# A change to a kernel

A Trainium2 kernel in raw Bass. Each change is traced through the code before it is run; then its result is given, and at the end why.

## The kernel

This version passes the check below. Parts that the changes do not touch are left out, as marked.

~~~python
from contextlib import ExitStack
import concourse.bass as bass
from concourse import mybir
from concourse.alu_op_type import AluOpType as ALU
F32 = mybir.dt.float32
I32 = mybir.dt.int32
ACT = mybir.ActivationFunctionType
AX = mybir.AxisListType
N = 128
C = 32
G, S = 4, 32
NC = N * C
GC = G * C
BANK = 512
Q = 8
LOADS = 4
SQ = S // Q
E0, K0, H0 = 16, 8, 128
SEG = N // E0
SEGI = N // SEG
SEGT = SEGI * N
E3 = 8
# ... lines 23 to 41 left out
FAR = 1.0e30
# ... lines 43 to 64 left out
        self.name, self.s, self.at = name, {}, {}
        self.src, self.dst, self.scratch = src, dst, scratch
        self.eps, self.e2 = eps, e2
        self.ready = None
        self.function = None
        self.banks_free = []
        self.wbank = self.wcol = 0
def build(nc, x_d, par_d, row_d, mask_d, w1_d, w2_d, w2l_d, out_d):
    with ExitStack() as ctx:
        def sb(name, shape, dt=F32):
            return ctx.enter_context(nc.sbuf_tensor(name, shape, dt))
# ... lines 76 to 78 left out
        XC = sb("x_cols", [N, NC])
        Z = sb("z", [N, NC])
        SQR = sb("squares", [N, NC])
        ZT = sb("z_t", [GC, S, N])
        AB = sb("ab", [N, 2 * NC])
# ... lines 84 to 99 left out
        same16 = sb("same16", [N, SEG, E0])
        shift = sb("shift", [N, N])
        eps = sb("eps", [N, 4])
# ... lines 103 to 112 left out
        gw = sb("gw", [GC, 2, N])
        PSUM = ctx.enter_context(nc.psum_tensor("psum", [N, 8 * BANK], F32))
        def bank(b, cols=BANK, n=1):
            return PSUM[:, b * BANK:b * BANK + (n - 1) * BANK + cols]
# ... lines 117 to 133 left out
        families = {
            "norm": "sum:8 mean:8 centred:8 square:8 sumsq:8 std:8 rstd:8 z:8",
            "turn": "zt_ps:8 zt:8",
            "weights": "w_half:4 w_dve:4 w_pe:1",
            "ones": "one:8",
            "tri": "zt_ps:8 zt:8 proj:32 sig:32 gate_ps:8 gate:8 lin:32 k_ps:8 k_act:4 k_dve:4 kt_ps:8 kt:8"
                   " o_ps:8 o_sq:8 o_sum:8 o_std:8 o_rstd:8 o_rg:8 o_mul:8 xg:8 xb:8 done:8",
            "turn_x": "ps:8 act:4 dve:4",
            "rec": "w_half:2 w_dve:1 w_pe:1 wx_ps:8 wx:8 bn:4 bnc:2 bn_ps:3 std1:1 bnw:5 step_ps:56 step_y0:29 step_y1:29 edge_ps:2"
                   " edge:2 chk:3 chk_ps:1 flag:3 y_ps:8 done:8",
        }
        shared = {}
        def stage(name, kinds, own="", src=None, dst=None, scratch=None, eps=0, e2=0.0):
            L = Stage(name, src, dst, scratch, eps, e2)
            for kind in kinds.split():
                if kind not in shared:
                    shared[kind] = [0, {}]
                    for word in families[kind].split():
                        shared[kind][1][word.split(":")[0]] = sem(f"{kind}_{word.split(':')[0]}")
                before, sems = shared[kind]
                shared[kind][0] += 1
                for word in families[kind].split():
                    key, n = word.split(":")
                    L.s[key], L.at[key] = sems[key], before * int(n)
            for key in own.split():
                L.s[key], L.at[key] = sem(f"{name}_{key}"), 0
            return L
        def wait_all(eng, levels):
            for s, v in levels:
# ... lines 163 to 169 stand in the diff
        v1 = stage("V1", "turn_x", src=XC, dst=XR)
        sc = stage("SC", "norm turn", "pads w_dve w_pool conv row0 row1 kept chk chk_ps flag g_conv g_row0 g_row1"
                   " y_ps done", src=XR, eps=2, e2=0.0)
# ... lines 173 to 186 stand in the diff
        v2.ready = x_done(sc)
        r2.ready = [turned(v2)] * Q
        t3.ready = x_chunks(r2)
        f3.ready = x_chunks(t3)
        for L in (t0, t1, t3, f3):
            L.function = ACT.Sigmoid
        f0.function = ACT.Exp
        r1.banks_free = [(t1.s["o_mul"], t1.at["o_mul"] + S // 4)]
        t3.banks_free = x_done(r2)
        f3.banks_free = [(t3.s["o_mul"], t3.at["o_mul"] + S // 4)]
        def ln_parts():
            return [stats[:, k, :].rearrange("p (q s g) -> p q s g", q=Q, g=G) for k in range(4)]
        def over_c(t):
            return t.unsqueeze(3).to_broadcast([N, SQ, G, C])
        def by_block(t):
            return t[:, 0:NC].rearrange("p (s g c) -> p s g c", g=G, s=S)
        LN_STEPS = Q + 3
        def ln_dve_step(dve, L, u):
            X4 = by_block(L.src) if L is sc else blocks(L.src).rearrange("p g s c -> p s g c")
            Z4, SQ4 = by_block(Z), by_block(SQR)
            SUM, MEAN, SS, RSTD = ln_parts()
            q, before, first = u, u - 1, u - 2
            if 0 <= q < Q:
                wait_all(dve, L.ready[q])
                r = slice(SQ * q, SQ * (q + 1))
                dve.tensor_reduce(SUM[:, q], X4[:, r], AX.X, ALU.add).then_inc(L.s["sum"], 1)
            if 0 <= before < Q:
                dve.wait_ge(L.s["square"], L.at["square"] + before + 1)
                dve.tensor_reduce(SS[:, before], SQ4[:, SQ * before:SQ * (before + 1)], AX.X, ALU.add)\
                    .then_inc(L.s["sumsq"], 1)
            if 0 <= q < Q:
                dve.wait_ge(L.s["sum"], L.at["sum"] + q + 1)
                dve.tensor_scalar(MEAN[:, q], SUM[:, q], 1.0 / C, None, ALU.mult).then_inc(L.s["mean"], 1)
            if 0 <= first < Q:
                dve.wait_ge(L.s["std"], L.at["std"] + first + 1)
                dve.reciprocal(RSTD[:, first], SUM[:, first]).then_inc(L.s["rstd"], 1)
            if 0 <= q < Q:
                dve.wait_ge(L.s["mean"], L.at["mean"] + q + 1)
                dve.tensor_tensor(Z4[:, r], X4[:, r], over_c(MEAN[:, q]), ALU.subtract).then_inc(L.s["centred"], 1)
        def ln_act_step(act, L, u):
# ... lines 227 to 234 left out
            if 0 <= q < Q:
                act.wait_ge(L.s["sumsq"], L.at["sumsq"] + q + 1)
                act.activation(SUM[:, q], SS[:, q], ACT.Sqrt, bias=eps[:, L.eps:L.eps + 1],
                               scale=(1.0 + L.e2) / C).then_inc(L.s["std"], 1)
# ... lines 239 to 241 left out
            if 0 <= q < Q:
# ... lines 243 to 246 left out
                act.activation(dst, bank(q % 2), ACT.Copy).then_inc(L.s["zt"], 1)
        def ln_pool_step(pool, L, u):
            q = u - 2
            if 0 <= q < Q:
# ... lines 251 to 258 left out
                pool.tensor_tensor(Z4[:, r, :, 0:last_c], Z4[:, r, :, 0:last_c], rstd, ALU.mult).then_inc(L.s["z"], 1)
        def ln_dve(dve, L):
            for u in range(LN_STEPS):
                ln_dve_step(dve, L, u)
# ... lines 263 to 277 left out
        def turn_pe(pe, L, b, src, ps="zt_ps", act="zt_act", dve="zt_dve"):
# ... lines 279 to 283 left out
        def turn_copy(eng, L, b, dst, done, ps="zt_ps"):
            eng.wait_ge(L.s[ps], L.at[ps] + b + 1)
            if b % 2:
                eng.tensor_copy(dst, bank(b % 2)).then_inc(L.s[done], 1)
            else:
                eng.activation(dst, bank(b % 2), ACT.Copy).then_inc(L.s[done], 1)
        def block_of(t):
            return lambda s: t[:, s * GC:(s + 1) * GC]
        def turn_z_pe(pe, L, b):
            pe.wait_ge(L.s["z"], L.at["z"] + b + 1)
            if "one" in L.s:
                pe.wait_ge(L.s["one"], L.at["one"] + b + 1)
            if b >= 2:
                pe.wait_ge(L.s["zt"], L.at["zt"] + b - 1)
            for k in range(4):
                m = pe.transpose(bank(b % 2)[:, k * N:(k + 1) * N], block_of(Z)(4 * b + k), ident[:, :])
            m.then_inc(L.s["zt_ps"], 1)
        def turn_all_z_pe(pe, L):
            for b in range(S // 4):
                turn_z_pe(pe, L, b)
        def consts_pool(pool):
# ... lines 305 to 312 left out
            for k, v in enumerate((EPS_C * EPS, EPS, EPS_C)):
                pool.memset(eps[:, k:k + 1], v).then_inc(const_pool, 1)
# ... lines 315 to 317 left out
            pool.memset(gw[:, :, :], 0.0).then_inc(const_pool, 1)
        def consts_dve(dve):
            dve.wait_ge(const_pool, POOL_CONSTS)
            i3 = ident[:, :]
            dve.tensor_reduce(d32[:, :], i3.rearrange("p (g c) -> p c g", g=G), AX.X, ALU.add).then_inc(const_dve, 1)
            dve.tensor_reduce(m4[:, :], i3.rearrange("p (g c) -> p g c", g=G), AX.X, ALU.add).then_inc(const_dve, 1)
            dve.tensor_reduce(d16[:, :], i3.rearrange("p (s e) -> p e s", e=E0), AX.X, ALU.add).then_inc(const_dve, 1)
            dve.tensor_reduce(m8[:, :], i3.rearrange("p (s e) -> p s e", e=E0), AX.X, ALU.add).then_inc(const_dve, 1)
            dve.wait_ge(const_dve, 4)
            g_c = [N, G, C]
            dve.tensor_scalar(cent[:, :].rearrange("p (g c) -> p g c", g=G), m4[:, :].unsqueeze(2).to_broadcast(g_c),
                              -1.0 / C, None, ALU.mult).then_inc(const_dve, 1)
            dve.wait_ge(const_dve, 5)
            dve.tensor_tensor(cent[:, :], cent[:, :], ident[:, :], ALU.add).then_inc(const_dve, 1)
            dve.tensor_scalar(same32[:, :, :], d32[:, :].unsqueeze(1).to_broadcast(g_c), 1.0 / G, None, ALU.mult)\
                .then_inc(const_dve, 1)
            dve.tensor_copy(same16[:, :, :], d16[:, :].unsqueeze(1).to_broadcast([N, SEG, E0])).then_inc(const_dve, 1)
            dve.tensor_copy(e16[:, :, :], d16[0:E0, :].unsqueeze(1).to_broadcast([E0, SEG, E0])).then_inc(const_dve, 1)
            dve.tensor_scalar(fold[:, :].rearrange("p (g c) -> p g c", g=G), m4[:, :].unsqueeze(2).to_broadcast(g_c),
                              d32[:, C - 1:C], -1.0, ALU.mult, ALU.mult).then_inc(const_dve, 1)
            dve.wait_ge(const_dve, 10)
            dve.tensor_tensor(fold[:, :], fold[:, :], ident[:, :], ALU.add).then_inc(const_dve, 1)
# ... lines 340 to 349 left out
        def tri_weights1_dve(dve, L):
            l, sm = L.name, L.s["w_half"]
            dve.tensor_scalar(scaled[l][:, :], pcol(f"{l}_w"), pcol(f"{l}_lnw"), None, ALU.mult).then_inc(sm, 1)
            dve.tensor_scalar(wotmp[l][:, GC:], pcol(f"{l}_wo"), pcol(f"{l}_low"), None, ALU.mult).then_inc(sm, 1)
            dve.tensor_scalar(lnb_at[l][:, :], last[:, :, :].rearrange("p g c -> p (g c)"), pcol(f"{l}_lnb", C), None,
                              ALU.mult).then_inc(sm, 1)
            dve.wait_ge(sm, L.at["w_half"] + 2)
            dve.tensor_tensor(wotmp[l][:, 0:GC].rearrange("p (g c) -> p g c", g=G),
                              wotmp[l][:, GC:].unsqueeze(1).to_broadcast([GC, G, C]),
                              m4[:, :].unsqueeze(2).to_broadcast([GC, G, C]), ALU.mult).then_inc(sm, 1)
        def tri_weights2_dve(dve, L):
            l, sm = L.name, L.s["w_dve"]
            dve.wait_ge(L.s["w_pe"], L.at["w_pe"] + 1)
            w, m = by_groups(bank(L.wbank)[:, 0:5 * C], 5)
            dve.tensor_tensor(wp[l][:, :, :].rearrange("p k (g c) -> p k g c", g=G), w, m, ALU.mult).then_inc(sm, 1)
# ... lines 365 to 367 left out
        def tri_weights_pe(pe, L):
# ... lines 369 to 375 left out
            fold_biases(pe, bank(L.wbank)[:, 0:5 * C], scaled[l][:, :], prow(f"{l}_b"), lnb_at[l][:, :], pcol(f"{l}_w", C))\
                .then_inc(L.s["w_pe"], 1)
        LIN = BANK // 2
        TRI_LN = 5
        KB = [2, 3, 4, 5]
        GB = [6, 7]
        def tri_pe(pe, L):
# ... lines 383 to 406 left out
            pe.wait_ge(L.s["ab" if L is t1 else "lin"], L.at["ab" if L is t1 else "lin"] + S)
            pe.wait_ge(L.s["zt"], L.at["zt"] + S // 4)
# ... lines 409 to 445 left out
        def k_copy(eng, L, b):
            eng.wait_ge(L.s["k_ps"], L.at["k_ps"] + b + 1)
            out = Z[:, :].rearrange("p (s g c) -> p c g s", g=G, c=C)[:, 4 * b:4 * b + 4]
            src = bank(KB[b % 4]).rearrange("p (c g s) -> p c g s", c=4, g=G)
            if b % 2:
                eng.tensor_copy(out, src).then_inc(L.s["k_dve"], 1)
            else:
                eng.activation(out, src, ACT.Copy).then_inc(L.s["k_act"], 1)
        def tri_act(act, L, after):
            for b in range(S // 4):
# ... lines 456 to 462 left out
                act.activation(GATE[:, b * BANK:(b + 1) * BANK], bank(GB[b % 2]), ACT.Sigmoid).then_inc(L.s["gate"], 1)
# ... lines 464 to 473 left out
            def out_deviation(b):
                act.wait_ge(L.s["o_sum"], L.at["o_sum"] + b + 1)
                act.activation(stats[:, 0, 16 * b:16 * b + 16], stats[:, 2, 16 * b:16 * b + 16], ACT.Sqrt,
                               bias=eps[:, 1:2], scale=1.0 / C).then_inc(L.s["o_std"], 1)
            for t in range(TRI_LN + LN_STEPS if after else S // 4 + 2):
                if t < S // 4:
                    act.wait_ge(L.s["kt_ps"], L.at["kt_ps"] + t + 1)
                    act.activation(ZT[:, 4 * t:4 * t + 4, :], bank(t % 2), ACT.Copy).then_inc(L.s["kt"], 1)
# ... lines 482 to 487 left out
        def tri_dve(dve, L, after, between={}):
            to_ab = AB[:, :].rearrange("p (a c g s) -> p a g s c", a=2, c=C, g=G)
            for s in range(S):
# ... lines 491 to 501 left out
                dve.tensor_tensor(dst, lin, sig, ALU.mult).then_inc(L.s["lin"], 1)
# ... lines 503 to 512 left out
            def out_inverse(b):
                dve.wait_ge(L.s["o_std"], L.at["o_std"] + b + 1)
                dve.reciprocal(stats[:, 3, 16 * b:16 * b + 16], stats[:, 0, 16 * b:16 * b + 16]).then_inc(L.s["o_rstd"], 1)
            def out_gate(b):
                dve.wait_ge(L.s["o_rg"], L.at["o_rg"] + b + 1)
                if b >= 2:
                    dve.wait_ge(L.s["done"], L.at["done"] + b - 1)
# ... lines 520 to 531 left out
        def tri_pool(pool, L, after):
# ... lines 533 to 556 left out
            for t in range(TRI_LN + LN_STEPS if after else S // 4 + 4):
                b = t - 3
                if 0 <= b < S // 4:
                    pool.wait_ge(L.s["o_rstd"], L.at["o_rstd"] + b + 1)
                    g = GATE[:, b * BANK:(b + 1) * BANK].rearrange("p (n c) -> p n c", c=C)
                    pool.tensor_tensor(g, g, stats[:, 3, 16 * b:16 * b + 16].unsqueeze(2).to_broadcast([N, 16, C]),
                                       ALU.mult).then_inc(L.s["o_rg"], 1)
                b = t - 4
                if 0 <= b < S // 4:
                    pool.wait_ge(L.s["o_mul"], L.at["o_mul"] + b + 1)
                    pool.tensor_tensor(X4[:, :, 4 * b:4 * b + 4, :].rearrange("p g s c -> p s g c"),
                                       XB[:, b * BANK:(b + 1) * BANK].rearrange("p (s g c) -> p s g c", s=4, g=G),
                                       TMP[:, b % 2, 0:BANK].rearrange("p (s g c) -> p s g c", s=4, g=G), ALU.add)\
                        .then_inc(L.s["done"], 1)
                if after:
                    ln_pool_step(pool, after, t - TRI_LN)
        def turn_x_pe(pe, V):
            src = V.src[:, :].rearrange("p (n c) -> p c n", c=C)
            wait_all(pe, V.ready)
            for b in range(C // 4):
                if b >= 4:
                    pe.wait_ge(V.s["dve" if b % 2 else "act"], V.at["dve" if b % 2 else "act"] + b // 2 - 1)
                for k in range(4):
                    m = pe.transpose(bank(b % 4)[:, k * N:(k + 1) * N], src[:, 4 * b + k, :], ident[:, :])
                m.then_inc(V.s["ps"], 1)
        def turn_x_copy(eng, V, odd):
            dst = V.dst[:, :].rearrange("p (n c) -> p c n", c=C)
            for b in range(odd, C // 4, 2):
                eng.wait_ge(V.s["ps"], V.at["ps"] + b + 1)
                src = bank(b % 4).rearrange("p (c n) -> p c n", c=4)
                if odd:
                    eng.tensor_copy(dst[:, 4 * b:4 * b + 4, :], src).then_inc(V.s["dve"], 1)
                else:
                    eng.activation(dst[:, 4 * b:4 * b + 4, :], src, ACT.Copy).then_inc(V.s["act"], 1)
        LOG = AB[:, 0:SEGT + K0]
        REPL = AB[:, SEGT + K0:2 * (SEGT + K0)]
        PROB = SQR[:, 0:SEGT]
# ... lines 594 to 599 stand in the diff
        pool32 = sb("pool32", [N, C])
        w1 = sb("w1", [C + 1, E0, H0])
        w2 = sb("w2", [H0, E0, C])
        w2l = sb("w2l", [C, E0])
        hid = sb("hid", [N, 2, E0])
        o2 = sb("o2", [C, SEG, E0])
        outm = sb("outm", [N, SEG, C])
        def f0_weights_dve(dve):
            v = gw[:, :, :].rearrange("p q (b r e) -> p q b r e", b=G, r=2)
            for q in range(2):
                dve.tensor_tensor(v[:, q, :, q, :], pcol("gate").unsqueeze(1).to_broadcast([GC, G, E0]),
# ... lines 611 to 624 stand in the diff
                              start=True, stop=True)
            m.then_inc(L.s["cand_ps"], 1)
            pe.wait_ge(L.s["fin"], L.at["fin"] + 4)
            pe.matmul(bank(7)[:, 0:SEG * K0 + 1], e16[:, :, :], cand[:, 3, :], start=True, stop=True)\
# ... lines 629 to 637 stand in the diff
                    pe.wait_ge(L.s["wt_dve" if b % 2 else "wt_act"], L.at["wt_dve" if b % 2 else "wt_act"] + b // 2)
                for k in range(4):
# ... lines 640 to 651 stand in the diff
            pe.wait_ge(L.s["pad"], L.at["pad"] + 2)
            pe.wait_ge(par_in, PAR_LOADS)
            for e in range(E0):
                m = pe.matmul(bank(6)[:, 288 + e:289 + e], w1[:, e, :], hid[0:C + 1, 0, e:e + 1], start=True, stop=True)
            m.then_inc(L.s["h_ps"], 1)
            pe.wait_ge(L.s["h"], L.at["h"] + 1)
            for e in range(E0):
                m = pe.matmul(bank(6)[0:C, 320 + e:321 + e], w2[:, e, :], hid[:, 1, e:e + 1], start=True, stop=True)
            m.then_inc(L.s["o_ps"], 1)
            pe.wait_ge(L.s["plt"], L.at["plt"] + 2)
            pe.matmul(bank(6)[:, 352:352 + C], o2[:, :, :], ident[0:C, 0:C], start=True, stop=True).then_inc(L.s["outm_ps"], 1)
            pe.wait_ge(L.s["outm"], L.at["outm"] + 1)
            for V in (t1, t3):
                pe.wait_ge(V.s["w_dve"], V.at["w_dve"] + TRI_W)
            for b in range(SEGI // 2):
                if b >= 4:
                    pe.wait_ge(L.s["done"], L.at["done"] + b - 3)
                for k in range(2):
                    i = 2 * b + k
                    m = pe.matmul(bank(b % 4)[:, k * SEG * C:(k + 1) * SEG * C], WGT[:, i * N:(i + 1) * N],
                                  outm[:, :, :], start=True, stop=True)
                m.then_inc(L.s["y_ps"], 1)
        def f0_act(act):
            L = f0
            for b in range(4):
# ... lines 677 to 684 stand in the diff
                act.wait_ge(L.s["wt_ps"], L.at["wt_ps"] + b + 1)
                act.activation(WT[:, 4 * b:4 * b + 4, :], bank(b % 2), ACT.Copy).then_inc(L.s["wt_act"], 1)
            act.wait_ge(L.s["h_ps"], L.at["h_ps"] + 1)
            act.activation(hid[:, 1, :], bank(6)[:, 288:288 + E0], ACT.Gelu).then_inc(L.s["h"], 1)
        def f0_pool(pool):
            pool.memset(LOG[:, SEGT:], -FAR).then_inc(f0.s["pad"], 1)
            pool.wait_ge(f0.s["pad"], 1)
            pool.memset(hid[C:C + 1, 0, :], 1.0).then_inc(f0.s["pad"], 1)
# ... lines 693 to 701 stand in the diff
            dve.wait_ge(L.s["cand"], L.at["cand"] + 1)
            dve.max(cand[:, 1, 0:K0], cand[:, 0, 0:nk]).then_inc(L.s["fin"], 1)
            dve.wait_ge(L.s["fin"], L.at["fin"] + 1)
            dve.match_replace(out=cand[:, 2, 0:nk], in_to_replace=cand[:, 1, 0:K0], in_values=cand[:, 0, 0:nk],
                              imm_value=-3.0 * FAR).then_inc(L.s["fin"], 1)
            dve.wait_ge(L.s["fin"], L.at["fin"] + 2)
            dve.tensor_tensor(cand[:, 3, 0:nk], cand[:, 2, 0:nk], cand[:, 0, 0:nk], ALU.not_equal).then_inc(L.s["fin"], 1)
            dve.tensor_copy(cand[:, 3, nk:nk + 1], cand[:, 1, 0:1]).then_inc(L.s["fin"], 1)
            dve.wait_ge(L.s["mk_ps"], L.at["mk_ps"] + 1)
# ... lines 711 to 718 stand in the diff
            dve.tensor_scalar(top[:, 3, :], top[:, 1, :], -1.0, FAR, ALU.add, ALU.mult).then_inc(L.s["sel"], 1)
            dve.wait_ge(L.s["sel"], L.at["sel"] + 3)
            dve.tensor_tensor(top[:, 4, :], top[:, 2, :], top[:, 3, :], ALU.add).then_inc(L.s["sel"], 1)
            dve.wait_ge(L.s["sel"], L.at["sel"] + 4)
# ... lines 723 to 742 stand in the diff
            dve.wait_ge(L.s["plt_ps"], L.at["plt_ps"] + 1)
            dve.tensor_copy(hid[0:C, 0, :], bank(6)[0:C, 264:264 + E0]).then_inc(L.s["plt"], 1)
            dve.wait_ge(L.s["o_ps"], L.at["o_ps"] + 1)
# ... lines 746 to 752 stand in the diff
                dve.wait_ge(L.s["y_ps"], L.at["y_ps"] + b + 1)
                for k in range(2):
                    x = xi[:, 2 * b + k]
# ... lines 756 to 761 stand in the diff
        bns = sb("bns", [GC, 8, 6])
        mv = sb("mv", [GC, 12])
        flag_f = sb("flag_f", [1, 2])
        flag_i = sb("flag_i", [1, 1], I32)
        wbn = sb("wbn", [GC, GC])
        wbnt = sb("wbnt", [GC, GC])
        rec_w = {}
        for L in (r1, r2):
            rec_w[L.name] = {k: sb(f"{L.name}_{k}", [GC, GC]) for k in ("wbd", "wraw", "vt")}
            rec_w[L.name] |= {"wbn": wbn, "wbnt": wbnt}
        def rec_weights1_dve(dve, L):
            W = rec_w[L.name]
            for name, key in (("W", "wbd"), ("VT", "vt")):
                dve.tensor_tensor(W[key][:, :].rearrange("p (g c) -> p g c", g=G),
                                  pcol(f"{L.name}_{name}").unsqueeze(1).to_broadcast([GC, G, C]),
                                  m4[:, :].unsqueeze(2).to_broadcast([GC, G, C]), ALU.mult).then_inc(L.s["w_half"], 1)
        def rec_weights2_dve(dve, L):
            dve.wait_ge(L.s["w_pe"], L.at["w_pe"] + 1)
            dve.tensor_copy(rec_w[L.name]["wraw"][:, :], bank(L.wbank)[:, L.wcol:L.wcol + GC]).then_inc(L.s["w_dve"], 1)
        def rec_weights_pe(pe, L):
            pe.wait_ge(L.s["w_half"], L.at["w_half"] + 2)
            pe.transpose(bank(L.wbank)[:, L.wcol:L.wcol + GC], rec_w[L.name]["wbd"][:, :], ident[:, :])\
                .then_inc(L.s["w_pe"], 1)
        ztk = ZT[:, :, :].rearrange("p s f -> p (s f)")
# ... lines 786 to 791 left out
        def rec_pe(pe, L):
            W = rec_w[L.name]
            pe.wait_ge(L.s["w_dve"], L.at["w_dve"] + 1)
            for b in range(-1, 8):
# ... lines 796 to 799 left out
                if b == 0:
                    wait_all(pe, L.banks_free)
                pe.wait_ge(L.s["zt"], L.at["zt"] + b + 1)
# ... lines 803 to 850 left out
            for b in range(S // 4):
                if b >= 4:
                    pe.wait_ge(L.s["done"], L.at["done"] + b - 3)
# ... lines 854 to 857 left out
        def rec_act(act, L):
            act.wait_ge(L.s["bnc"], L.at["bnc"] + 1)
            act.activation(mv[:, 6:7], mv[:, 5:6], ACT.Sqrt, bias=eps[:, 1:2]).then_inc(L.s["std1"], 1)
            warm_table(act, ACT.Sigmoid)
            act.wait_ge(L.s["bnw"], L.at["bnw"] + 3)
            bias = mv[:, 9:10]
            for first, steps, before in ROUNDS:
                with act.Fori(0, steps // 2) as pair:
                    for k in range(2):
                        for h in range(STREAMS):
                            act.wait_ge(L.s["step_ps"], pair * 4 + (L.at["step_ps"] + 2 * (before + k) + h + 1))
                            act.activation(chunks(Y, pair * 2 + (first + k + 1), h), bank(2 * h + k, NS), ACT.Sigmoid,
                                           bias=bias).then_inc(L.s[f"step_y{h}"], 1)
            act.wait_ge(L.s["flag"], L.at["flag"] + 3)
            differs = act.value_load(flag_i[0:1, 0:1], min_val=0, max_val=1)
            with act.If(differs != 0):
                with act.Fori(0, GENERAL_ROUNDS) as r:
                    with act.Fori(0, CHUNK // 2) as pair:
                        for k in range(2):
                            for h in range(STREAMS):
                                act.wait_ge(L.s["g_ps"], r * (2 * CHUNK) + pair * 4 + (L.at["g_ps"] + 2 * k + h + 1))
                                act.activation(chunks(Y, pair * 2 + (k + 1), h), bank(2 * h + k, NS), ACT.Sigmoid,
                                               bias=bias).then_inc(L.s[f"g_y{h}"], 1)
        def rec_pool(pool, L):
            pool.wait_ge(L.s["z"], L.at["z"] + Q)
# ... lines 883 to 891 left out
        def rec_dve(dve, L, after):
# ... lines 893 to 900 left out
            dve.tensor_tensor(mv[:, 2:3], mv[:, 0:1], bank(6, 1), ALU.subtract).then_inc(L.s["bn"], 1)
            dve.wait_ge(L.s["bn"], L.at["bn"] + 2)
            dve.tensor_tensor(mv[:, 3:4], mv[:, 2:3], mv[:, 2:3], ALU.mult).then_inc(L.s["bn"], 1)
            dve.wait_ge(L.s["bn"], L.at["bn"] + 3)
            dve.tensor_tensor(mv[:, 4:5], mv[:, 3:4], mv[:, 1:2], ALU.add).then_inc(L.s["bn"], 1)
# ... lines 906 to 908 left out
            dve.reciprocal(mv[:, 7:8], mv[:, 6:7]).then_inc(L.s["bnw"], 1)
            dve.wait_ge(L.s["bnw"], L.at["bnw"] + 1)
            dve.tensor_tensor(mv[:, 8:9], mv[:, 7:8], pcol(f"{L.name}_gamma"), ALU.mult).then_inc(L.s["bnw"], 1)
            dve.wait_ge(L.s["bnw"], L.at["bnw"] + 2)
            dve.tensor_tensor(mv[:, 11:12], bank(6, 1), mv[:, 8:9], ALU.mult).then_inc(L.s["bnc"], 1)
            dve.wait_ge(L.s["bnc"], L.at["bnc"] + 2)
            dve.tensor_tensor(mv[:, 9:10], pcol(f"{L.name}_beta"), mv[:, 11:12], ALU.subtract).then_inc(L.s["bnw"], 1)
            dve.tensor_scalar(W["wbn"][:, :], W["wbd"][:, :], mv[:, 8:9], None, ALU.mult).then_inc(L.s["bnw"], 1)
# ... lines 917 to 925 left out
            dve.tensor_tensor(old[:, 1, :], old[:, 0, :], starts, ALU.subtract).then_inc(L.s["chk"], 1)
# ... lines 927 to 939 left out
            for b in range(1 + LN_STEPS if after else S // 4):
                if b < S // 4:
                    dve.wait_ge(L.s["y_ps"], L.at["y_ps"] + b + 1)
                    x = X4[:, :, 4 * b:4 * b + 4, :].rearrange("p g s c -> p s g c")
                    dve.tensor_tensor(x, x, bank(4 + b % 4).rearrange("p (s g c) -> p s g c", s=4, g=G), ALU.add)\
                        .then_inc(L.s["done"], 1)
# ... lines 946 to 955 left out
        def scan_weights_pool(pool):
            pool.memset(toep[:, :, :, :], 0.0).then_inc(sc.s["w_dve"], 1)
            pool.wait_ge(sc.s["w_dve"], sc.at["w_dve"] + 1)
# ... lines 959 to 971 left out
        def scan_pool(pool):
            L = sc
            pool.wait_ge(L.s["z"], L.at["z"] + Q)
            pool.memset(SCN[:, 0, :], 0.0).then_inc(L.s["pads"], 1)
            pool.memset(SCN[:, 1:, 0:ROWB:ROWB - 1], 0.0).then_inc(L.s["pads"], 1)
            pool.wait_ge(L.s["zt"], L.at["zt"] + NB // 4)
# ... lines 978 to 980 left out
        def scan_pe(pe):
# ... lines 982 to 1015 left out
            for b in range(NB // 4):
# ... lines 1017 to 1019 left out
                if b >= 4:
                    pe.wait_ge(L.s["done"], L.at["done"] + b - 3)
# ... lines 1022 to 1025 left out
        def scan_dve(dve):
            L = sc
            dve.wait_ge(L.s["zt"], L.at["zt"] + NB // 4)
# ... lines 1029 to 1064 left out
            for b in range(NB // 4):
                dve.wait_ge(L.s["y_ps"], L.at["y_ps"] + b + 1)
                x = XR[:, b * BANK:(b + 1) * BANK]
                dve.tensor_tensor(x, x, bank(4 + b % 4), ALU.add).then_inc(L.s["done"], 1)
        wr = sb("wr", [GC, G, E3])
        we = sb("we", [GC, E3, G, C])
        rank = sb("rank", [N, E3])
        NE = N * E3
        RT = [AB[:, k * NE:(k + 1) * NE].rearrange("p (n e) -> p n e", e=E3) for k in range(8)]
        M1, M2, R1M, R2M, DIF, W1S, W2S = (SQR[:, k * N:(k + 1) * N] for k in range(7))
        HALF = Z[:, 0:2 * BANK].rearrange("p (h f) -> p h f", h=2)
        F3_COLS = E3 + E3 * C
        def f3_weights_pool(pool):
            for e in range(E3):
                pool.memset(rank[:, e:e + 1], float(E3 - e)).then_inc(f3.s["rank"], 1)
        def f3_weights_dve(dve):
            L = f3
            dve.wait_ge(L.s["w_pe"], L.at["w_pe"] + 1)
            src = bank(L.wbank)
            dve.tensor_tensor(wr[:, :, :], src[:, 0:E3].unsqueeze(1).to_broadcast([GC, G, E3]),
                              m4[:, :].unsqueeze(2).to_broadcast([GC, G, E3]), ALU.mult).then_inc(L.s["w_dve"], 1)
            w, m = by_groups(src[:, E3:F3_COLS], E3)
            dve.tensor_tensor(we[:, :, :, :], w, m, ALU.mult).then_inc(L.s["w_dve"], 1)
        def f3_weights_pe(pe):
            a, b = PAR["router"][0], ROW["router_b"][0]
            fold_biases(pe, bank(f3.wbank)[:, 0:F3_COLS], par[:, a:a + F3_COLS], row[0:1, b:b + F3_COLS])\
# ... lines 1091 to 1105 stand in the diff
                if s >= 3:
                    pe.wait_ge(L.s["e_mul"], L.at["e_mul"] + s - 2)
                for h in range(2):
                    o = bank(2 + 2 * (s % 3) + h)
                    e = slice(4 * h, 4 * h + 4)
                    m = pe.matmul(o, ZT[:, s, :], we[:, e, :, :], start=True, stop=True)
                m.then_inc(L.s["e_ps"], 1)
        def f3_act(act):
            L = f3
            act.wait_ge(L.s["rt_ps"], L.at["rt_ps"] + 1)
            act.activation(RT[0].rearrange("p n e -> p (n e)"), bank(2, n=2), ACT.Copy).then_inc(L.s["rt"], 1)
            act.wait_ge(L.s["diff"], L.at["diff"] + 1)
            act.activation(W1S, DIF, ACT.Sigmoid).then_inc(L.s["sg"], 1)
            act.activation(W2S, DIF, ACT.Sigmoid, scale=-1.0).then_inc(L.s["sg"], 1)
        def f3_dve(dve):
            L = f3
            n = [0]
            sm = L.s["top"]
            def then(ins):
                n[0] += 1
                ins.then_inc(sm, 1)
                dve.wait_ge(sm, n[0])
            def per_e(t):
                return t.unsqueeze(2).to_broadcast([N, N, E3])
# ... lines 1130 to 1149 stand in the diff
                if s >= 2:
                    dve.wait_ge(L.s["e_half"], L.at["e_half"] + s - 1)
                o = (2 + 2 * (s % 3)) * BANK
                dve.tensor_tensor(TMP[:, s % 2, :].rearrange("p (e g c) -> p e g c", e=E3, g=G),
                                  PSUM[:, o:o + 2 * BANK].rearrange("p (e g c) -> p e g c", e=E3, g=G),
                                  wts[:, s].unsqueeze(3).to_broadcast([N, E3, G, C]), ALU.mult).then_inc(L.s["e_mul"], 1)
            def total(s):
                dve.wait_ge(L.s["e_half"], L.at["e_half"] + s + 1)
                dve.tensor_reduce(GATE[:, s * GC:(s + 1) * GC],
                                  HALF[:, s % 2, :].rearrange("p (e f) -> p f e", e=E3 // 2), AX.X, ALU.add)\
                    .then_inc(L.s["e_sum"], 1)
            for s in range(S + 1):
                if s < S:
                    weigh(s)
                if s >= 1:
# ... lines 1165 to 1170 stand in the diff
                    pool.wait_ge(L.s["e_mul"], L.at["e_mul"] + s + 1)
                    if s >= 2:
                        pool.wait_ge(L.s["e_sum"], L.at["e_sum"] + s - 1)
                    pool.tensor_tensor(HALF[:, s % 2, :], TMP[:, s % 2, 0:BANK], TMP[:, s % 2, BANK:], ALU.add)\
                        .then_inc(L.s["e_half"], 1)
                if s >= 1 and s % 4 == 0:
                    b = s // 4 - 1
                    pool.wait_ge(L.s["e_sum"], L.at["e_sum"] + s)
                    x = X4[:, :, 4 * b:4 * b + 4, :].rearrange("p g s c -> p s g c")
                    pool.tensor_tensor(x, x, GATE[:, b * BANK:(b + 1) * BANK].rearrange("p (s g c) -> p s g c", s=4, g=G),
                                       ALU.add).then_inc(L.s["done"], 1)
        for L, b, col in ((t0, 2, 0), (t1, 2, 0), (t3, 3, 0), (f3, 4, 0), (r1, 5, 0), (r2, 5, GC)):
            L.wbank, L.wcol = b, col
        def later_weights_pe(pe):
            tri_weights_pe(pe, t1)
# ... lines 1186 to 1189 left out
        def later_weights_dve(dve):
            tri_weights2_dve(dve, t1)
# ... lines 1192 to 1197 left out
        def _(sp):
# ... lines 1199 to 1211 left out
            for b in range(S // 4):
                sp.wait_ge(f3.s["done"], f3.at["done"] + b + 1)
# ... lines 1214 to 1236 left out
        def _(act):
# ... lines 1238 to 1240 left out
            ln_act(act, f0)
            f0_act(act)
            ln_act(act, t1)
            tri_act(act, t1, r1)
# ... lines 1245 to 1251 left out
            tri_act(act, t3, f3)
            f3_act(act)
        @block.vector
        def _(dve):
            consts_dve(dve)
            ln_dve_step(dve, t0, 0)
            dve.wait_ge(par_first, PAR_FIRST)
            tri_weights1_dve(dve, t0)
            for u in range(1, LN_STEPS):
                ln_dve_step(dve, t0, u)
                if u == 1:
                    tri_weights2_dve(dve, t0)
            tri_dve(dve, t0, None, {
                4: lambda dve: tri_weights1_dve(dve, t1), 8: lambda dve: tri_weights1_dve(dve, t3), 12: lambda dve: rec_weights1_dve(dve, r1),
                16: lambda dve: rec_weights1_dve(dve, r2), 20: f0_weights_dve})
# ... lines 1267 to 1273 stand in the diff
            ln_dve(dve, sc)
            scan_dve(dve)
            turn_x_copy(dve, v2, 1)
            ln_dve(dve, r2)
            rec_dve(dve, r2, t3)
            tri_dve(dve, t3, f3)
            f3_dve(dve)
        @block.tensor
        def _(pe):
# ... lines 1283 to 1287 left out
            tri_pe(pe, t1)
# ... lines 1289 to 1295 left out
def packed(inputs, np):
# ... lines 1297 to 1301 left out
    L0, L1, L3, F0, F3 = "L0_conv_", "L1_conv_", "L3_conv_", "L0_ffn_", "L3_ffn_"
# ... lines 1303 to 1344 left out
~~~

## The check

Each version is built for the chip and then run in the instruction-level simulator with its race detector on. The run must end, and the outputs must be finite and agree with the reference within bounds. A version can fail by a data race, a semaphore race, a deadlock, NaN or inf, wrong values, a read of memory that it has not written, or a refusal by the build. The simulator fills memory that was never written with NaN and refuses most reads of bytes that still belong to an earlier tile.

## Change 1, to the kernel above

~~~diff
--- before.py
+++ after.py
@@ -163,7 +163,7 @@
                 eng.wait_ge(s, v)
         t0 = stage("L0", "norm weights ones tri", "at_ps at_act at_dve", src=XR, scratch=XC, eps=0, e2=EPS)
         v0 = stage("V0", "turn_x", src=XR, dst=XC)
-        f0 = stage("F0", "norm turn", "w_dve lg_ps lg_act pad top cand_ps cand fin mk_ps mk sel exp tot_ps tot w wt_ps"
+        f0 = stage("F0", "norm turn", "w_dve lg_ps lg_act pad best top neg cand_ps cand fin mk_ps mk sel exp sum tot_ps tot w wt_ps"
                    " wt_act wt_dve pool_ps pl plt_ps plt h_ps h o_ps outm_ps outm y_ps done", src=XC, eps=1, e2=0.0)
         t1 = stage("L1", "norm weights ones tri", "ab", src=XC, scratch=XR, eps=0, e2=EPS)
         r1 = stage("R1", "norm turn rec", "g_ps g_y0 g_y1 g_edge_ps g_edge", src=XC, eps=1, e2=0.0)
@@ -173,14 +173,14 @@
         v2 = stage("V2", "turn_x", src=XR, dst=XC)
         r2 = stage("R2", "norm turn rec", "g_ps g_y0 g_y1 g_edge_ps g_edge", src=XC, eps=1, e2=0.0)
         t3 = stage("L3", "norm weights ones tri", src=XC, scratch=XR, eps=0, e2=EPS)
-        f3 = stage("F3", "norm ones turn", "w_dve w_pe rank rt_ps rt top diff sg e_ps e_mul e_half e_sum done", src=XC, eps=1, e2=0.0)
+        f3 = stage("F3", "norm ones turn", "w_dve w_pe rank hot rt_ps rt top diff sg e_ps e_mul e_half e_sum done", src=XC, eps=1, e2=0.0)
         x_done = lambda L: [(L.s["done"], L.at["done"] + S // 4)]
         x_chunks = lambda L: [[(L.s["done"], L.at["done"] + q + 1)] for q in range(Q)]
         turned = lambda L: [(L.s["act"], L.at["act"] + 4), (L.s["dve"], L.at["dve"] + 4)]
         t0.ready = X_LOADED
         v0.ready = x_done(t0)
         f0.ready = [turned(v0)] * Q
-        t1.ready = [[(f0.s["done"], SEGI // 2)]] * Q
+        t1.ready = [[(f0.s["done"], min(2 * (q % 4) + 2 + SEGI * (q // 4), SEGI // 2))] for q in range(Q)]
         r1.ready = x_chunks(t1)
         v1.ready = x_done(r1)
         sc.ready = [turned(v1)] * Q
@@ -594,6 +594,7 @@
         WGT = SQR[:, SEGT:2 * SEGT]
         WT = GATE[:, 0:SEGI * N].rearrange("p (i f) -> p i f", i=SEGI)
         PM = TMP[:, 0, 0:SEG * C].rearrange("p (s c) -> p s c", s=SEG)
+        best = sb("best", [N, 4 * K0])
         top = sb("top", [N, 6, K0])
         cand = sb("cand", [E0, 4, SEG * K0 + 1])
         small = sb("small", [N, 16])
@@ -611,14 +612,16 @@
                                   m4[:, :].unsqueeze(2).to_broadcast([GC, G, E0]), ALU.mult).then_inc(f0.s["w_dve"], 1)
         def f0_pe(pe):
             L = f0
-            turn_all_z_pe(pe, L)
-            pe.wait_ge(L.s["zt"], L.at["zt"] + S // 4)
             pe.wait_ge(L.s["w_dve"], L.at["w_dve"] + 2)
-            for b in range(4):
-                for q in range(2):
-                    m = pe.matmul(bank(2 + b), gw[:, q, :], ZT[:, 16 * q + 4 * b:16 * q + 4 * b + 4, :],
-                                  start=(q == 0), stop=(q == 1))
-                m.then_inc(L.s["lg_ps"], 1)
+            for b in range(-1, S // 4):
+                if b + 1 < S // 4:
+                    turn_z_pe(pe, L, b + 1)
+                if b >= 0:
+                    q, r = b // 4, b % 4
+                    pe.wait_ge(L.s["zt"], L.at["zt"] + b + 1)
+                    m = pe.matmul(bank(2 + r), gw[:, q, :], ZT[:, 4 * b:4 * b + 4, :], start=(q == 0), stop=(q == 1))
+                    if q == 1:
+                        m.then_inc(L.s["lg_ps"], 1)
             pe.wait_ge(L.s["top"], L.at["top"] + 1)
             for s in range(SEG):
                 m = pe.matmul(bank(6)[0:E0, s * K0:(s + 1) * K0], ident[:, s * E0:(s + 1) * E0], top[:, 0, :],
@@ -629,9 +632,13 @@
                 .then_inc(L.s["mk_ps"], 1)
             pe.wait_ge(L.s["lg_act"], L.at["lg_act"] + 4)
             later_weights_pe(pe)
-            pe.wait_ge(L.s["exp"], L.at["exp"] + 1)
-            pe.matmul(bank(6)[:, 256:257], same16[:, :, :], small[:, 1:2], start=True, stop=True)\
-                .then_inc(L.s["tot_ps"], 1)
+            zi = Z[:, :].rearrange("p (r i g c) -> p i g r c", r=2, i=SEGI, g=G)
+            def pool_rows(b):
+                name = "wt_dve" if b % 2 else "wt_act"
+                pe.wait_ge(L.s[name], L.at[name] + b // 2 + 1)
+                for i in range(4 * b, 4 * b + 4):
+                    m = pe.matmul(bank(7)[:, 128:128 + SEG * C], WT[:, i, :], zi[:, i], start=(i == 0), stop=(i == SEGI - 1))
+                return m
             pe.wait_ge(L.s["w"], L.at["w"] + 1)
             for b in range(SEGI // 4):
                 if b >= 2:
@@ -640,12 +647,13 @@
                     i = 4 * b + k
                     m = pe.transpose(bank(b % 2)[:, k * N:(k + 1) * N], WGT[:, i * N:(i + 1) * N], ident[:, :])
                 m.then_inc(L.s["wt_ps"], 1)
-            pe.wait_ge(L.s["wt_act"], L.at["wt_act"] + 2)
-            pe.wait_ge(L.s["wt_dve"], L.at["wt_dve"] + 2)
-            zi = Z[:, :].rearrange("p (r i g c) -> p i g r c", r=2, i=SEGI, g=G)
-            for i in range(SEGI):
-                m = pe.matmul(bank(7)[:, 128:128 + SEG * C], WT[:, i, :], zi[:, i], start=(i == 0), stop=(i == SEGI - 1))
-            m.then_inc(L.s["pool_ps"], 1)
+                if b == 1:
+                    pe.wait_ge(L.s["sum"], L.at["sum"] + 1)
+                    pe.matmul(bank(6)[:, 256:257], same16[:, :, :], small[:, 4:5], start=True, stop=True)\
+                        .then_inc(L.s["tot_ps"], 1)
+                if b >= 1:
+                    pool_rows(b - 1)
+            pool_rows(SEGI // 4 - 1).then_inc(L.s["pool_ps"], 1)
             pe.wait_ge(L.s["pl"], L.at["pl"] + 2)
             pe.matmul(bank(6)[0:C, 264:264 + E0], pool32[:, :], d16[:, :], start=True, stop=True).then_inc(L.s["plt_ps"], 1)
             pe.wait_ge(L.s["plt"], L.at["plt"] + 1)
@@ -677,8 +685,11 @@
                 act.wait_ge(L.s["lg_ps"], L.at["lg_ps"] + b + 1)
                 act.activation(LOG[:, b * BANK:(b + 1) * BANK], bank(2 + b), ACT.Identity, bias=pcol("gate_b"))\
                     .then_inc(L.s["lg_act"], 1)
-            act.wait_ge(L.s["mk"], L.at["mk"] + 2)
+            act.wait_ge(L.s["neg"], L.at["neg"] + 1)
             act.activation(PROB, LOG[:, 0:SEGT], ACT.Exp, bias=small[:, 0:1], accum_out=small[:, 1:2])\
+                .then_inc(L.s["exp"], 1)
+            act.wait_ge(L.s["mk_ps"], L.at["mk_ps"] + 1)
+            act.activation(small[:, 3:4], bank(7)[:, SEG * K0:SEG * K0 + 1], ACT.Exp, bias=top[:, 0, 0:1], scale=-1.0)\
                 .then_inc(L.s["exp"], 1)
             warm_table(act, ACT.Gelu)
             for b in range(0, SEGI // 4, 2):
@@ -693,9 +704,14 @@
             pool.wait_ge(f0.s["pad"], 2)
         def f0_dve(dve):
             L = f0
-            dve.wait_ge(L.s["lg_act"], L.at["lg_act"] + 4)
+            for b in range(4):
+                dve.wait_ge(L.s["lg_act"], L.at["lg_act"] + b + 1)
+                dve.max(best[:, b * K0:(b + 1) * K0], LOG[:, b * BANK:(b + 1) * BANK]).then_inc(L.s["best"], 1)
+            dve.wait_ge(L.s["best"], L.at["best"] + 4)
+            dve.max(top[:, 0, :], best[:, :]).then_inc(L.s["top"], 1)
+            dve.wait_ge(L.s["top"], L.at["top"] + 1)
+            dve.tensor_scalar(small[:, 0:1], top[:, 0, 0:1], -1.0, None, ALU.mult).then_inc(L.s["neg"], 1)
             dve.wait_ge(L.s["pad"], L.at["pad"] + 2)
-            dve.max(top[:, 0, :], LOG[:, 0:SEGT]).then_inc(L.s["top"], 1)
             dve.wait_ge(L.s["cand_ps"], L.at["cand_ps"] + 1)
             nk = SEG * K0
             dve.tensor_copy(cand[:, 0, 0:nk], bank(6)[0:E0, 0:nk]).then_inc(L.s["cand"], 1)
@@ -711,8 +727,7 @@
             seg = TMP[:, 1, 0:nk].rearrange("p (s k) -> p s k", s=SEG)
             dve.tensor_tensor(seg, bank(7, nk).rearrange("p (s k) -> p s k", s=SEG),
                               m8[:, :].unsqueeze(2).to_broadcast([N, SEG, K0]), ALU.mult).then_inc(L.s["mk"], 1)
-            dve.tensor_scalar(small[:, 0:1], bank(7)[:, nk:nk + 1], -1.0, None, ALU.mult).then_inc(L.s["mk"], 1)
-            dve.wait_ge(L.s["mk"], L.at["mk"] + 2)
+            dve.wait_ge(L.s["mk"], L.at["mk"] + 1)
             dve.tensor_reduce(top[:, 1, :], seg.rearrange("p s k -> p k s"), AX.X, ALU.add).then_inc(L.s["sel"], 1)
             dve.wait_ge(L.s["sel"], L.at["sel"] + 1)
             dve.tensor_tensor(top[:, 2, :], top[:, 1, :], top[:, 0, :], ALU.mult).then_inc(L.s["sel"], 1)
@@ -723,20 +738,25 @@
             dve.match_replace(out=REPL, in_to_replace=top[:, 4, :], in_values=LOG, imm_value=-3.0 * FAR)\
                 .then_inc(L.s["sel"], 1)
             dve.wait_ge(L.s["sel"], L.at["sel"] + 5)
-            dve.tensor_tensor(WGT, REPL[:, 0:SEGT], LOG[:, 0:SEGT], ALU.not_equal).then_inc(L.s["sel"], 1)
-            dve.wait_ge(L.s["tot_ps"], L.at["tot_ps"] + 1)
-            dve.reciprocal(small[:, 2:3], bank(6)[:, 256:257]).then_inc(L.s["tot"], 1)
-            dve.wait_ge(L.s["tot"], L.at["tot"] + 1)
-            dve.wait_ge(L.s["sel"], L.at["sel"] + 6)
-            dve.scalar_tensor_tensor(out=WGT, in0=WGT, scalar=small[:, 2:3], in1=PROB, op0=ALU.mult, op1=ALU.mult)\
+            dve.wait_ge(L.s["exp"], L.at["exp"] + 1)
+            dve.scalar_tensor_tensor(out=WGT, in0=REPL[:, 0:SEGT], scalar=-2.0 * FAR, in1=PROB, op0=ALU.is_lt, op1=ALU.mult)\
                 .then_inc(L.s["w"], 1)
+            dve.wait_ge(L.s["exp"], L.at["exp"] + 2)
+            dve.tensor_tensor(small[:, 4:5], small[:, 1:2], small[:, 3:4], ALU.mult).then_inc(L.s["sum"], 1)
             for b in range(1, SEGI // 4, 2):
                 dve.wait_ge(L.s["wt_ps"], L.at["wt_ps"] + b + 1)
                 dve.tensor_copy(WT[:, 4 * b:4 * b + 4, :], bank(b % 2)).then_inc(L.s["wt_dve"], 1)
+                if b == 1:
+                    dve.wait_ge(L.s["tot_ps"], L.at["tot_ps"] + 1)
+                    dve.reciprocal(small[:, 2:3], bank(6)[:, 256:257]).then_inc(L.s["tot"], 1)
+                    dve.wait_ge(L.s["tot"], L.at["tot"] + 1)
+                    dve.tensor_tensor(small[:, 5:6], small[:, 2:3], small[:, 3:4], ALU.mult).then_inc(L.s["tot"], 1)
             later_weights_dve(dve)
             dve.wait_ge(L.s["pool_ps"], L.at["pool_ps"] + 1)
             own = m8[:, :].unsqueeze(2).to_broadcast([N, SEG, C])
-            dve.tensor_tensor(PM, bank(7)[:, 128:128 + SEG * C].rearrange("p (s c) -> p s c", s=SEG), own, ALU.mult)\
+            dve.wait_ge(L.s["tot"], L.at["tot"] + 2)
+            dve.scalar_tensor_tensor(out=PM, in0=bank(7)[:, 128:128 + SEG * C].rearrange("p (s c) -> p s c", s=SEG),
+                                     scalar=small[:, 5:6], in1=own, op0=ALU.mult, op1=ALU.mult)\
                 .then_inc(L.s["pl"], 1)
             dve.wait_ge(L.s["pl"], L.at["pl"] + 1)
             dve.tensor_reduce(pool32[:, :], PM.rearrange("p s c -> p c s"), AX.X, ALU.add).then_inc(L.s["pl"], 1)
@@ -746,7 +766,8 @@
             dve.tensor_tensor(o2[:, :, :], bank(6)[0:C, 320:320 + E0].unsqueeze(1).to_broadcast([C, SEG, E0]),
                               w2l[:, :].unsqueeze(1).to_broadcast([C, SEG, E0]), ALU.add).then_inc(L.s["plt"], 1)
             dve.wait_ge(L.s["outm_ps"], L.at["outm_ps"] + 1)
-            dve.tensor_tensor(outm[:, :, :], bank(6)[:, 352:352 + C].unsqueeze(1).to_broadcast([N, SEG, C]), own, ALU.mult)\
+            dve.scalar_tensor_tensor(out=outm[:, :, :], in0=bank(6)[:, 352:352 + C].unsqueeze(1).to_broadcast([N, SEG, C]),
+                                     scalar=small[:, 5:6], in1=own, op0=ALU.mult, op1=ALU.mult)\
                 .then_inc(L.s["outm"], 1)
             xi = XC[:, :].rearrange("p (s i c) -> p i s c", s=SEG, i=SEGI)
             for b in range(SEGI // 2):
@@ -756,6 +777,10 @@
                     i = dve.tensor_tensor(x, x, bank(b % 4)[:, k * SEG * C:(k + 1) * SEG * C]
                                           .rearrange("p (s c) -> p s c", s=SEG), ALU.add)
                 i.then_inc(L.s["done"], 1)
+                if b % 2:
+                    ln_dve_step(dve, t1, b // 2)
+            for u in range(SEGI // 4, LN_STEPS):
+                ln_dve_step(dve, t1, u)
         Y = AB[:, 0:NC + 1]
         starts = Y[:, 0:NC:CHUNK]
         old = sb("old", [GC, 2, NCH])
@@ -1091,15 +1116,21 @@
                 .then_inc(f3.s["w_pe"], 1)
         def f3_pe(pe):
             L = f3
-            turn_all_z_pe(pe, L)
             pe.wait_ge(L.s["w_dve"], L.at["w_dve"] + 2)
-            pe.wait_ge(L.s["zt"], L.at["zt"] + S // 4)
-            wait_all(pe, L.banks_free)
-            for b in range(2):
-                for k in range(16):
-                    m = pe.matmul(bank(2 + b)[:, k * G * E3:(k + 1) * G * E3], ZT[:, 16 * b + k, :], wr[:, :, :],
+            def route(b):
+                pe.wait_ge(L.s["zt"], L.at["zt"] + b + 1)
+                for s in range(4 * b, 4 * b + 4):
+                    m = pe.matmul(bank(2 + s // 16)[:, s % 16 * G * E3:(s % 16 + 1) * G * E3], ZT[:, s, :], wr[:, :, :],
                                   start=True, stop=True)
-            m.then_inc(L.s["rt_ps"], 1)
+                return m
+            for b in range(S // 4):
+                turn_z_pe(pe, L, b)
+                if b == 6:
+                    wait_all(pe, L.banks_free)
+                    for a in range(b):
+                        route(a)
+            route(6)
+            route(7).then_inc(L.s["rt_ps"], 1)
             for s in range(S):
                 if s == 0:
                     pe.wait_ge(L.s["rt"], L.at["rt"] + 1)
@@ -1130,20 +1161,21 @@
             ranks = rank[:, :].unsqueeze(1).to_broadcast([N, N, E3])
             dve.wait_ge(L.s["rank"], L.at["rank"] + E3)
             dve.wait_ge(L.s["rt"], L.at["rt"] + 1)
-            def choose(logits, m, rm, hot):
+            def choose(logits, m, rm, hot, second=False):
                 then(dve.tensor_reduce(m, logits, AX.X, ALU.max))
+                if second:
+                    dve.tensor_tensor(DIF, M1, M2, ALU.subtract).then_inc(L.s["diff"], 1)
                 then(dve.tensor_tensor(hot, logits, per_e(m), ALU.is_equal))
                 then(dve.tensor_tensor(hot, hot, ranks, ALU.mult))
                 then(dve.tensor_reduce(rm, hot, AX.X, ALU.max))
                 then(dve.tensor_tensor(hot, hot, per_e(rm), ALU.is_equal))
             choose(RT[0], M1, R1M, RT[1])
             then(dve.scalar_tensor_tensor(out=RT[2], in0=RT[1], scalar=-FAR, in1=RT[0], op0=ALU.mult, op1=ALU.add))
-            choose(RT[2], M2, R2M, RT[3])
-            dve.tensor_tensor(DIF, M1, M2, ALU.subtract).then_inc(L.s["diff"], 1)
+            choose(RT[2], M2, R2M, RT[3], second=True)
             dve.wait_ge(L.s["sg"], L.at["sg"] + 2)
-            then(dve.tensor_tensor(RT[1], RT[1], per_e(W1S), ALU.mult))
             then(dve.tensor_tensor(RT[3], RT[3], per_e(W2S), ALU.mult))
-            then(dve.tensor_tensor(RT[4], RT[1], RT[3], ALU.add))
+            dve.wait_ge(L.s["hot"], L.at["hot"] + 1)
+            then(dve.tensor_tensor(RT[4], RT[5], RT[3], ALU.add))
             wts = RT[4].rearrange("p (s g) e -> p s e g", g=G)
             def weigh(s):
                 dve.wait_ge(L.s["e_ps"], L.at["e_ps"] + s + 1)
@@ -1165,6 +1197,8 @@
                     total(s - 1)
         def f3_pool(pool):
             L = f3
+            pool.wait_ge(L.s["sg"], L.at["sg"] + 1)
+            pool.tensor_tensor(RT[5], RT[1], W1S.unsqueeze(2).to_broadcast([N, N, E3]), ALU.mult).then_inc(L.s["hot"], 1)
             X4 = blocks(XC)
             for s in range(S + 1):
                 if s < S:
@@ -1267,7 +1301,6 @@
             turn_x_copy(dve, v0, 1)
             ln_dve(dve, f0)
             f0_dve(dve)
-            ln_dve(dve, t1)
             tri_dve(dve, t1, r1)
             rec_dve(dve, r1, None)
             turn_x_copy(dve, v1, 1)
~~~

### Trace

1. Hunks in order.
- Stages: f0 gains semaphores `best`, `neg`, `sum`; f3 gains `hot`; `t1.ready` becomes per chunk.
- SBUF: `best` [128, 32] is new, 128 bytes per partition.
- `f0_pe`: turns (banks 0, 1) interleaved with logits (banks 2 to 5); pooling (bank 7) and total (bank 6) interleaved with the WGT turns.
- `f0_act`: exp uses the row maximum; a second exp reads bank 7 column 128 into `small[:, 3:4]`.
- `f0_dve`: four partial maxima, a fused mask and product, and a row factor `small[:, 5:6]` in PM and outm; t1's norm steps move into the y loop.
- `f3_pe`: routing is split. `f3_dve`/`f3_pool`: DIF moves earlier, the RT[1] product goes to Pool into RT[5].
- Vector block: `ln_dve(dve, t1)` removed.

2. Semaphore names. `best`, `neg`, `sum`, `hot` are created by `own.split()` with `at` 0. The printed stages ask for about 59 shared and 75 own semaphores after the change, under the 256 on the core, of which some are reserved, even with a few hidden ones. Closed.

3. `t1.ready`. With SEGI = 16 the values are 2, 4, 6, 8, 8, 8, 8, 8. A y trip b writes rows i = 2b, 2b+1 for every segment. Position n = 16*seg + i, and a block index is n % 32, so chunk q < 4 holds i = 4q to 4q+3 and needs trips up to 2q+1, which is `done` 2q+2. Chunks 4 to 7 wait for 8. The values are sufficient.

4. Logits. Trip b = -1 turns chunk 0. Trip 0 turns chunk 1, waits `zt` 1, and writes bank 2 with start. Trip 4 turns chunk 5, waits `zt` 5 and adds into bank 2, giving `lg_ps` 1. Trip 7 gives `lg_ps` 4. Do interleaved groups clear each other? The Trainium skill's PSUM page says that a first matmul clears bits in its own bank only; each group has its own bank. V0 left banks 0 to 3 free, since `f0.ready` is `turned(v0)`. Closed.

5. Maxima. Each `dve.max` waits for `lg_act` b+1 and writes `best[:, 8b:8b+8]`; the merge waits `best` 4. The top 8 of four top-8 lists equals the top 8 of all 2048. `neg` waits `top` 1. The pad wait still precedes `match_replace`, the only reader of LOG's pad. Closed.

6. Softmax algebra. PROB = exp(l - rowmax), `small[1]` is its row sum, and `small[3]` = exp(rowmax - the expert's maximum over all segments), an exponent of at most 0. The product is the row's share at the expert's scale and `same16` sums the shares. The factor `small[5]` = `small[3]`/total. Pooling has output partition n, the row of WGT, so PM may be scaled afterwards. The y matmul contracts over n, so scaling `outm` by n is equally right. Overflow is not possible.

7. Mask. Replaced entries are -3e30 and `is_lt` compares with -2e30; ordinary logits are far above. An unselected target is -1e30, which matches the pad only. One fused product, after `sel` 5 and `exp` 1, reads REPL and PROB, all in SBUF. The PM and outm forms each have one PSUM tensor, one SBUF tensor and one pointer scalar, which is legal. `small[5]` is ordered by `tot` 2.

8. WGT turns and pooling. b = 0: turn into bank 0. b = 1: turn into bank 1, wait `sum` 1, total into bank 6, then pool_rows(0) after `wt_act` 1. DVE issues `sum` before waiting `wt_ps` 2, and `sum` needs `exp` 2, which needs only `mk_ps`. No cycle. b = 2 waits `wt_act` 1; b = 3 waits `wt_dve` 1; the last group waits `wt_dve` 2. Does pooling overwrite bank 7 column 128 before ACT has read it? `sum` follows `exp` 2, so no.

9. Bank 7 reads. ACT waits `mk_ps` 1 and reads `bank(7)[:, 128:129]`; DVE waits `mk_ps` 1 and reads `bank(7, nk)`, columns 0 to 127. Nothing orders the two reads. The Trainium skill's PSUM page counts two engines reading one bank and quadrant at once as a collision. ACT first works through a 2048-element exp, about 1.9 µs, while DVE and PE go through the short candidate chain, so the overlap depends on timing. The bytes are disjoint and both are reads, so there is no data hazard in values. Whether the checker reports a read beside a read is not shown. This stays open as a possible B.

10. t1's steps in the y loop. b = 1, 3, 5, 7 run u = 0 to 3, then u = 4 to 10 follow: all eleven once. Overwrites: centred writes Z, whose pooling readers ended by `pool_ps`. Squares of chunks 0 to 3 land in SQR columns 0 to 2047, PROB, already read before `w`. Chunks 4 to 7 land on WGT, which PE reads until the last y matmul; they wait for `done` 8. Closed.

11. Deadlock there? PE's last y trip waits `done` 4, reached at b = 3, where u = 1 waits only `square` 1 and DVE's own increments. PE is not needed for squares or std. No cycle in the printed lines.

12. PSUM banks under the overlap. PE may turn t1's z chunk 0 into bank 0 early. z needs `rstd` 0, issued in u = 2, after DVE waits `done` 6; y trips 4 and 5, banks 0 and 1, are read by then. Chunk 1 needs u = 3, after `done` 8. Could a projection enter banks 2 or 3 while y trips 6 and 7 are unread? `t1.banks_free` stays empty. If tri_pe turns chunk 1 before projecting chunk 0, as the new `f0_pe` does, u = 3's wait on `done` 8 covers it. Lines 383 to 406 are left out, so this remains unproved.

13. f3 routing. Turns 0 to 6, then `banks_free`, then routes 0 to 5, turn 7 (waits `zt` 6), routes 6 and 7. Each route waits `zt` a+1; columns are disjoint, s // 16 picks bank 2 or 3. `rt_ps` follows the last, and matmuls complete in order. t3's `o_mul` does not need turn 7. Closed.

14. f3 weights. DIF follows the completed M2 and M1. Pool reads RT[1] and W1S after `sg` 1; RT[1] was complete before `diff`, and the DVE write to it is gone. RT[5], AB columns 5120 to 6143, has no other user in F3. DVE waits `hot` 1 before the sum. `then` counts its own increments, so the removed call shifts nothing. Closed.

15. Weighing. No certain fault is found. Two possible ones remain, both B: the unordered reads of bank 7, and the hidden projection banks of t1. The riskiest new overlap is t1's norm inside the y loop, closed for SBUF by `t1.ready` reaching 8 for chunks 3 to 7, and for banks 0 and 1 by the `done` 6 wait in u = 2. The forecast is a pass.

Verdict before the run: it passes the check (chance of passing: 73 in 100).

### Result

The version failed with a data race.

~~~text
PsumBankConflict: PSUM bank conflict (core 0): Activation READ(psum) and the earlier DVE READ(psum) both use PSUM bank 7, partitions 0-31, and nothing orders them: the earlier instruction is DVE instruction #193 and engine Activation is only synchronized with DVE instructions through #192.
Prior Instruction I-2483 : DVE TensorTensor wait:S[F0_mk_ps]>=1 out=[dt.float32@tmp_set+1024:[[2048, 128], [1, 64]]] in=[dt.float32@psum_set+3584:[[4096, 128], [1, 64]], dt.float32@m8_set:[[8, 128], [1, 8], [0, 8]]] op=AluOpType.mult  update:S[F0_mk]++1
Current Instruction I-1080 : ACT Activation wait:S[F0_mk_ps]>=1 out=[dt.float32@small_set+3:[[16, 128], [1, 1]]] in=[dt.float32@psum_set+3648:[[4096, 128], [1, 1]], dt.float32@top_set:[[48, 128], [1, 1]], -1, 0] func=ActivationFunctionType.Exp  update:S[F0_exp]++1
~~~

## Trying a fix

Step 9 found this fault. I-1080, the ACT Exp on column 128, and I-2483, DVE instruction #193 on columns 0 to 63, both wait only for `F0_mk_ps`. ACT is ordered through #192 only. Waiting for `mk` 1, which I-2483 raises, supplies the missing order.

~~~diff
--- before.py
+++ after.py
@@ -689,5 +689,5 @@
             act.activation(PROB, LOG[:, 0:SEGT], ACT.Exp, bias=small[:, 0:1], accum_out=small[:, 1:2])\
                 .then_inc(L.s["exp"], 1)
-            act.wait_ge(L.s["mk_ps"], L.at["mk_ps"] + 1)
+            act.wait_ge(L.s["mk"], L.at["mk"] + 1)
             act.activation(small[:, 3:4], bank(7)[:, SEG * K0:SEG * K0 + 1], ACT.Exp, bias=top[:, 0, 0:1], scale=-1.0)\
                 .then_inc(L.s["exp"], 1)
~~~

`mk` rises when the DVE read of bank 7 completes, and DVE itself waited for `mk_ps`, so the ACT read follows both the matmul and that read. DVE reaches `mk` before its first wait on `exp`, and the candidate chain does not need the second exp, so no cycle arises. Pooling still follows `exp` 2 through `sum`. The remaining risk is a fault that this one hid, chiefly the projection banks of `t1` in left-out lines. Chance of passing: 83 in 100.

The patched version failed with a data race.

~~~text
RaceCondition: Single-core race (core 0)
READ(small) without proper synchronization with prior op WRITE(small) which is DVE instruction #200, but this READ is only synchronized with DVE instructions through #199.
Prior Instruction I-2497 : DVE TensorTensor wait:S[F0_exp]>=2 out=[dt.float32@small_set+4:[[16, 128], [1, 1]]] in=[dt.float32@small_set+1:[[16, 128], [1, 1]], dt.float32@small_set+3:[[16, 128], [1, 1]]] op=AluOpType.mult  update:S[F0_sum]++1
Current Instruction I-4562 :  PE Matmult wait:S[F0_sum]>=1 out=[dt.float32@psum_set+3328:[[4096, 128], [1, 1]]] in=[dt.float32@small_set+4:[[16, 128], [1, 1]], dt.float32@same16_set:[[128, 128], [1, 128]]] start_tensor_calc=True stop_tensor_calc=True tile_size=(128, 128) tile_position=(0, 0)  update:S[F0_tot_ps]++1
~~~

### A second try, on top of the first

The bank 7 conflict is gone, and a fault that it hid shows: the PE read of `small[:, 4:5]` passes `F0_sum` before DVE #200, the product I-2497, and is ordered through #199 only. F0's "norm" family already has the key `sum`. In `stage`, the change's own `sum` replaces that dictionary entry with `F0_sum` at 0, so the eight `tensor_reduce` steps of F0's norm raise it to 8, and the PE wait for 1 holds early. The shared `norm_sum` also loses those 8 while its count still includes F0: T1 would wait for 17 after 9 increments and hang. A distinct key cures both, whereas a larger wait count would cure only the read. No other own key of F0 or F3 repeats a family key.

~~~diff
--- before.py
+++ after.py
@@ -164,5 +164,5 @@
         t0 = stage("L0", "norm weights ones tri", "at_ps at_act at_dve", src=XR, scratch=XC, eps=0, e2=EPS)
         v0 = stage("V0", "turn_x", src=XR, dst=XC)
-        f0 = stage("F0", "norm turn", "w_dve lg_ps lg_act pad best top neg cand_ps cand fin mk_ps mk sel exp sum tot_ps tot w wt_ps"
+        f0 = stage("F0", "norm turn", "w_dve lg_ps lg_act pad best top neg cand_ps cand fin mk_ps mk sel exp share tot_ps tot w wt_ps"
                    " wt_act wt_dve pool_ps pl plt_ps plt h_ps h o_ps outm_ps outm y_ps done", src=XC, eps=1, e2=0.0)
         t1 = stage("L1", "norm weights ones tri", "ab", src=XC, scratch=XR, eps=0, e2=EPS)
@@ -649,5 +649,5 @@
                 m.then_inc(L.s["wt_ps"], 1)
                 if b == 1:
-                    pe.wait_ge(L.s["sum"], L.at["sum"] + 1)
+                    pe.wait_ge(L.s["share"], L.at["share"] + 1)
                     pe.matmul(bank(6)[:, 256:257], same16[:, :, :], small[:, 4:5], start=True, stop=True)\
                         .then_inc(L.s["tot_ps"], 1)
@@ -743,5 +743,5 @@
                 .then_inc(L.s["w"], 1)
             dve.wait_ge(L.s["exp"], L.at["exp"] + 2)
-            dve.tensor_tensor(small[:, 4:5], small[:, 1:2], small[:, 3:4], ALU.mult).then_inc(L.s["sum"], 1)
+            dve.tensor_tensor(small[:, 4:5], small[:, 1:2], small[:, 3:4], ALU.mult).then_inc(L.s["share"], 1)
             for b in range(1, SEGI // 4, 2):
                 dve.wait_ge(L.s["wt_ps"], L.at["wt_ps"] + b + 1)
~~~

`share` has one increment, by the product itself, so the PE wait for 1 orders the total and the pooling behind it and behind both exps. F0's norm returns to `norm_sum`, whose offsets of 8 per stage then agree for T1 and later stages. The number of semaphores stays the same. DVE issues the product before it waits for `wt_ps` 2, so no cycle arises. The projection banks of T1, in left-out lines, remain the main risk. Chance of passing: 86 in 100.

The patched version passed the check.

The run of the first patch confirms the `mk` wait for bank 7, and the second confirms both edits together, though not on a chip. No run showed the recounted hang of `t1`. The patch cures both faults and gives up only the overlap of the two reads. Making DVE wait for `exp` 2 would also order them, but would put selection behind both exps. "Exp on column 128" is false: nk is 64, so ACT reads column 64. The first try's "through `sum`" is false as well: that wait passed early, and pooling followed the second exp through `wt_act`, which ACT raises after both exps. "No other own key of F0 or F3 repeats a family key" holds only for the families that each of these stages uses: `w_dve` and `done` are also keys of families that neither uses. The projection-bank risk was a guess at left-out lines.

## Why change 1 failed

The Trainium skill's PSUM page decides the first fault: two engines on one bank and quadrant collide, reads against reads included, even at disjoint columns. When such reads overlap in time on a chip, the run ends with status 1004 and the reads mostly return wrong data; whether these two would overlap there was not tried. Before the change DVE made both reads and ACT waited for `mk` 2. Second rule: an own key must not repeat a key of a family that the stage uses, and before the change no own key of F0 did.

The trace in hindsight. Step 9 found the pair but left it open because "whether the checker reports a read beside a read is not shown". The page it cites already includes reads against reads, and step 15 then overrode the doubt with a pass. Step 9 also misnumbers the columns: SEG and K0 are both 8, so DVE reads columns 0 to 63 and ACT column 64. Steps 1 and 8 make the same slip with column 128. Step 9 is also false where it says that disjoint reads leave "no data hazard in values": by that page colliding reads mostly get wrong data.

Step 2 is false in closing the names: it counted semaphores and missed that `sum` is already a key of `norm`. Step 8's "`sum` follows `exp` 2" therefore fails, as the second message shows. Step 11 missed the hang of `t1`, which follows from the code though no run reached it.

To carry over. When a change gives a second engine its own PSUM access, require an order against every other engine's access to that bank and quadrant, reads and disjoint columns included. When it adds a stage semaphore, compare its name with the keys of the families that the stage already uses.
